# A change to a kernel

A Trainium2 kernel in raw Bass. Each change is traced through the code before it is run; then its result is given, and at the end why.

## The inputs

From the reference program:

~~~python
kernel_name = 'mk_audio_tower_d2_tok_audfeat2048_r4_244dca'
~~~

The reference program's inputs, by name, type and shape:

~~~text
x: float32 [64, 375, 1]
L0_tok_W: float32 [512, 128]
L0_tok_b: float32 [512]
L0_attn_Wq: float32 [512, 512]
L0_attn_Wk: float32 [512, 512]
L0_attn_Wv: float32 [512, 512]
L0_attn_Wp: float32 [512, 512]
L0_ffn_router_w: float32 [512, 16]
L0_ffn_gate_w: float32 [16, 512, 192]
L0_ffn_up_w: float32 [16, 512, 192]
L0_ffn_down_w: float32 [16, 192, 512]
L1_attn_Wq: float32 [512, 512]
L1_attn_Wk: float32 [512, 128]
L1_attn_Wv: float32 [512, 128]
L1_attn_Wo: float32 [512, 512]
L1_ffn_SU_ug: float32 [512]
L1_ffn_SU_dp: float32 [2048]
L1_ffn_Wscale_ug: float32 [4096]
L1_ffn_Wscale_dp: float32 [512]
L1_ffn_W_up: float32 [2048, 512]
L1_ffn_W_gate: float32 [2048, 512]
L1_ffn_W_down: float32 [512, 2048]
~~~

## The kernel

This version passes the check below. Parts that the changes do not touch are left out, as marked.

~~~python
from contextlib import ExitStack
import concourse.bass as bass
from concourse import mybir
F32, F32R, BF16 = mybir.dt.float32, mybir.dt.float32r, mybir.dt.bfloat16
I8, I16 = mybir.dt.int8, mybir.dt.int16
ALU = mybir.AluOpType
ACT = mybir.ActivationFunctionType
AX = mybir.AxisListType.X
P = 128
TILES = 2
TOK = TILES * P
T = 4
C = 512
KC = C // P
HALF = P // 2
H, D = 16, 32
KV = 4
GRP = H // KV
QKV1 = C + 2 * KV * D
E, F = 16, 192
# ... lines 21 to 23 left out
UNITS = 3 * E // 2
PAIRS = E // 2
MOE_F32 = 4 * KC * GU + 2 * 3 * C
I = 2048
# ... lines 28 to 37 left out
    def mark(self, ins, tile=None):
        ins.then_inc(self.sem, 1)
        self.n += 1
        self.of = [self.n if tile in (None, t) else n for t, n in enumerate(self.of)]
    def settle(self, tile=None):
        self.eng.wait_ge(self.sem, self.n if tile is None else self.of[tile])
def tower(nc, patches, tok_w, tok_b, att_w, router, moe_gu, moe_dn, l1_w, vec_cols, ws_dp, ffn_w,
          down_w, consts, out):
    with ExitStack() as ctx:
        def sb(name, shape, dt=F32, scope=ctx):
            return scope.enter_context(nc.sbuf_tensor(f"s_{name}", shape, dt))
        def sem(name):
            return ctx.enter_context(nc.semaphore(name))
        bank = [ctx.enter_context(nc.psum_tensor(f"bank{i}", [P, 512], F32)) for i in range(8)]
        with ExitStack() as raw_scope:
            ffn_raw = sb("ffn_raw", [P, FC * FCH], F32, raw_scope)
        moe_raw = sb("moe_raw", [P, MOE_F32])
        with ExitStack() as tail_scope:
            prod0 = sb("prod0", [P, TILES, T, C], F32, tail_scope)
            sides = [sb(f"side{n}", [P, KC, C], BF16, tail_scope) for n in range(3)]
        with ExitStack() as tail_scope:
            w1_hi = sb("w1_hi", [P, KC, QKV1], F32R, tail_scope)
            w1_lo = sb("w1_lo", [P, KC, QKV1], F32R, tail_scope)
        sb("tail", [P, FC * FCH - MOE_F32])
        big_raw = sb("big_raw", [P, 4 * KC * C])
        with ExitStack() as raw_scope:
# ... lines 64 to 69 stand in the diff
        bias_row = sb("bias_row", [1, C])
        seen01 = sb("seen01", [P, 2])
        swap_f = sb("swap_f", [P, P])
        wsdp = sb("wsdp", [P, C])
        con = sb("con", [P, K_REP])
        ident = con[:, K_ID:K_ID + P]
        rev = sb("rev", [P, E])
        xt_hi = sb("xt_hi", [P, KC, TOK], F32R)
        xt_lo = sb("xt_lo", [P, KC, TOK], F32R)
# ... lines 79 to 81 left out
        rw_hi = sb("rw_hi", [P, KC, E], F32R)
# ... lines 83 to 85 left out
        sudp_c, wsu_c, wsg_c = (cols[:, KC + n * FC:KC + (n + 1) * FC] for n in range(3))
        stats = sb("stats", [P, TILES, 6])
        mv = sb("mv", [P, TILES, 2])
        vare = sb("vare", [P, TILES])
# ... lines 90 to 95 stand in the diff
        ld_gu = [sem(f"ld_gu{s}") for s in range(4)]
        ld_dn = [sem(f"ld_dn{s}") for s in range(2)]
        ld_l1, ld_down = sem("ld_l1"), sem("ld_down")
        ld_ffn = [sem(f"ld_ffn{g}") for g in range(4)]
# ... lines 100 to 105 left out
        q16_ready, k16_ready, v16_ready, g_ready = sem("q16_ready"), sem("k16_ready"), sem("v16_ready"), sem("g_ready")
# ... lines 107 to 109 left out
        tern_done, seen_ready, qk_done = sem("tern_done"), sem("seen_ready"), sem("qk_done")
# ... lines 111 to 118 left out
        guh_ready, gu_ready, dnh_ready, dn_ready = sem("guh_ready"), sem("gu_ready"), sem("dnh_ready"), sem("dn_ready")
        resth_ready, rest_ready = sem("resth_ready"), sem("rest_ready")
        gate_done, up_done, cb_done = sem("gate_done"), sem("up_done"), sem("cb_done")
        dn_done, fold_done = sem("dn_done"), sem("fold_done")
        silu_done, mul_done, h_raw, h_hi, h_ready = sem("silu_done"), sem("mul_done"), sem("h_raw"), sem("h_hi"), sem("h_ready")
        w1h_ready, w1_ready = sem("w1h_ready"), sem("w1_ready")
# ... lines 125 to 133 left out
        h_ready0, rw_hi_ready = sem("h_ready0"), sem("rw_hi_ready")
        o1h_ready, o1_ready = sem("o1h_ready"), sem("o1_ready")
        XT_BANK = (1, 2, 1, 2, 1)
        WARM, GAP, FILL = (18, 24), 20, 7
        UP_HALF = 0.5 + 2.0 ** -24
        A, B, L, M = {}, {}, {}, {}
        with ExitStack() as s:
# ... lines 141 to 144 left out
            with ExitStack() as s2:
                A["patches"] = sb("patches", [P, TOK], F32, s2)
                A["tok_w"] = sb("tok_w", [P, C], F32, s2)
                A["tern_p"] = sb("tern_p", [P, KC, C], F32R, s2)
                A["side"] = [sb(f"side{j}", [P, KC, C], BF16, s2) for j in range(3, 5)]
# ... lines 150 to 153 left out
                A["xn"] = sb("xn0", [P, TILES, C], F32, s2)
                A["z"] = sb("z0", [P, TILES, C], F32, s2)
                A["by_pos"] = A["z"][:, 0, 0:TOK]
# ... lines 157 to 166 left out
                A["sc"] = sb("sc0", [P, 4, TILES, T, H], F32, s2)
                A["sh"] = sb("sh0", [P, 6, TILES, H], F32, s2)
            with ExitStack() as s2:
                B["dn_hi"] = sb("dn_hi", [P, 3, C], F32R, s2)
                B["dn_lo"] = sb("dn_lo", [P, 3, C], F32R, s2)
                B["silu"] = [sb(f"silu{j}", [P, TOK], F32, s2) for j in range(2)]
                B["hm"] = [sb(f"hm{j}", [P, TOK], F32, s2) for j in range(4)]
                B["sel"] = sb("sel", [P, E, P // 2], F32R, s2)
                B["fold"] = sb("fold", [P, 2, C], F32, s2)
                B["ht_hi"] = [sb(f"ht_hi{j}", [P, 3, TOK], F32R, s2) for j in range(2)]
                B["ht_lo"] = [sb(f"ht_lo{j}", [P, 3, TOK], F32R, s2) for j in range(2)]
                B["top"] = sb("top", [P, 8, TILES, E], F32, s2)
                B["tops"] = sb("tops", [P, 6, TILES], F32, s2)
# ... lines 180 to 187 stand in the diff
            L["prod"] = sb("prod1", [P, TILES, T, C], F32, s)
            L["sc"] = sb("sc1", [P, 4, TILES, T, H], F32, s)
            L["sh"] = sb("sh1", [P, 3, TILES, H], F32, s)
            M["w_hi"] = [sb(f"f_hi{j}", [P, KC, 2 * P], F32R, s) for j in range(2)]
            M["w_lo"] = [sb(f"f_lo{j}", [P, KC, 2 * P], F32R, s) for j in range(2)]
            M["hads"] = sb("hads", [P, 2, KC, P], F32R, s)
        with ExitStack() as s:
            M["silu"] = [sb(f"fs{j}", [P, TOK], F32, s) for j in range(2)]
            M["h"] = [sb(f"fh{j}", [P, TOK], F32, s) for j in range(2)]
            M["h_hi"] = [sb(f"fhh{j}", [P, TOK], F32R, s) for j in range(4)]
            M["h_lo"] = [sb(f"fhl{j}", [P, TOK], F32R, s) for j in range(4)]
            M["a"] = sb("fa", [P, 2, TOK], F32, s)
            M["u"] = sb("u", [P, 4, TOK], F32, s)
            M["u_hi"] = [sb(f"u_hi{j}", [P, 4, TOK], F32R, s) for j in range(2)]
            with ExitStack() as s2:
                M["xn"] = sb("xn3", [P, TILES, C], F32, s2)
            M["u_lo"] = [sb(f"u_lo{j}", [P, 4, TOK], F32R, s) for j in range(2)]
            M["xf_hi"] = sb("xf_hi", [P, KC, TOK], F32R, s)
            M["xf_lo"] = sb("xf_lo", [P, KC, TOK], F32R, s)
        B["xn"] = prod0[:, 0, 0:TILES, :]
        att_raw = [big_raw[:, m * KC * C:(m + 1) * KC * C].rearrange("p (k n) -> p k n", k=KC) for m in range(4)]
        down_raw = big_raw[:, :].rearrange("p (f n) -> p f n", f=FC)
        qkv1_raw = l1_raw[:, 0:KC * QKV1].rearrange("p (k n) -> p k n", k=KC)
        o1_raw = l1_raw[:, KC * QKV1:].rearrange("p (k n) -> p k n", k=KC)
# ... lines 212 to 218 left out
        def side_of(m, n):
            at = 2 * m + n if m < 3 else n
            if at < 5:
                return (sides + A["side"])[at][:]
# ... lines 223 to 234 left out
        def half_of(ap, i):
            return ap[:, 2 * i:2 * i + 2, :]
# ... lines 237 to 245 left out
        fold16 = key16[:, TILES * T * C:TILES * T * (C + C // 2)].rearrange("p (g d) -> p g d", d=D // 2)
        def heads(ap):
            return ap.rearrange("p (h d) -> p h d", h=H)
        def over_d(ap):
            return ap.unsqueeze(2).to_broadcast([P, H, D])
# ... lines 251 to 253 left out
        def tb(t, n):
            return bank[4 * t + n]
        def gate_bank(n):
            return bank[(1, 2, 3)[n % 3]]
        def up_bank(n):
            return bank[(5, 6, 7)[n % 3]]
        def cb_of(n):
            return (bank[0][:, 0:TOK], bank[0][:, TOK:2 * TOK], bank[4][:, 0:TOK])[n] if n < 3 \
                else up_bank(n)[:, TOK:2 * TOK]
        def tern_bank(k):
            return bank[(0, 4, 2, 6)[k]]
        @block.sync
        def _(sp):
# ... lines 267 to 273 left out
            sp.dma_start(cols[:], vec_cols).then_inc(ld_small, 16)
            sp.dma_start(router_raw[:], router).then_inc(ld_small, 16)
# ... lines 276 to 278 left out
            for n, (ready, moved) in enumerate(((k16_ready, k_swapped), (v16_ready, v_swapped))):
# ... lines 280 to 287 left out
            sp.dma_start(wsdp[:], ws_dp.to_broadcast([P, C])).then_inc(ld_small, 16)
# ... lines 289 to 291 left out
            for p in range(2, PAIRS):
                for e in (2 * p, 2 * p + 1):
                    sp.wait_ge(gu_ready, e - 3)
# ... lines 295 to 298 left out
            sp.wait_ge(gu_ready, E)
# ... lines 300 to 312 left out
        def _(pool):
            def rsqrt(n):
                for t in range(TILES):
                    pool.wait_ge(var_ready, TILES * n + t + 1)
                    pool.tensor_tensor(rstd[:, t:t + 1], vare[:, t:t + 1], neg_half[:], ALU.pow).then_inc(rstd_ready, 1)
            pool.memset(neg_half[:], -0.5).then_inc(pool_con, 1)
            pool.memset(onesf[:], 1.0).then_inc(con_ready, 1)
# ... lines 320 to 324 left out
            pool.tensor_copy(had[:], con[:, K_H:K_H + P]).then_inc(con_ready, 1)
            for j in range(2):
                pool.tensor_copy(swap_f[:, j * HALF:(j + 1) * HALF], ident[:, (1 - j) * HALF:(2 - j) * HALF]
                                 ).then_inc(con_ready, 1)
# ... lines 329 to 334 stand in the diff
            pool.tensor_tensor(rw_lo[:], router_raw[:], rw_hi[:].bitcast(F32), ALU.subtract).then_inc(rw_ready, 1)
            rsqrt(1)
            pool.wait_ge(h_ready0, 2)
            pool.memset(B["ct_hi"][:].bitcast(F32), 0.0).then_inc(ct_clear, 1)
            pool.memset(B["ct_lo"][:].bitcast(F32), 0.0).then_inc(ct_clear, 1)
            rsqrt(2)
            pool.wait_ge(ld_small, 48)
# ... lines 342 to 348 left out
        def _(act):
# ... lines 350 to 358 left out
            def side(m, n):
                act.wait_ge(half_ready, m + 1)
                if m == 3:
                    act.wait_ge(qkv0_done, TILES)
                act.activation(side_of(m, n), att_raw[m], ACT.Sign, bias=A["half"][:, m, n:n + 1]).then_inc(side_done, 1)
            def exp(n, src, dst):
                act.wait_ge(arg_ready, n + 1)
                act.activation(dst, src, ACT.Exp).then_inc(exp_done, 1)
            def xt_high(n):
                t = n % TILES
                act.wait_ge(xnt_done, n + 1)
                act.copy(xt_hi[:, :, t * P:(t + 1) * P], tb(t, XT_BANK[n // 2])[:].rearrange("p (k n) -> p k n", k=KC)
                         ).then_inc(xt_hi_ready, 1)
            def main_high(e):
                act.wait_ge(ld_gu[e % 4], 16 * (e // 4 + 1))
                if e >= 2:
                    act.wait_ge(up_done, unit_of(e - 2) + 1)
                act.copy(B["gu_hi"][e % 2][:], main_of(e)).then_inc(guh_ready, 1)
            def rest_high(e):
                act.wait_ge(ld_gu[e % 4], 16 * (e // 4 + 1))
                if e >= 2:
                    act.wait_ge(up_done, e // 2 * 3)
                act.copy(rest_part("rest_hi", e, 0), rest_of(e, 0))
                act.copy(rest_part("rest_hi", e, 1), rest_of(e, 1)).then_inc(resth_ready, 1)
# ... lines 383 to 400 stand in the diff
            act.copy(A["gx"][:, :, :, 1, :], bank[1][:, 0:2 * TILES * H].rearrange("p (m a h) -> p m a h", m=2, a=TILES)
# ... lines 402 to 414 stand in the diff
                act.wait_ge(ld_dn[p % 2], 16 * (p // 2 + 1))
                if p >= 1:
                    act.wait_ge(dn_done, p)
                act.copy(B["dn_hi"][:], moe_dn_raw(p)).then_inc(dnh_ready, 1)
            def gate_silu(n):
# ... lines 420 to 422 left out
                act.activation(B["silu"][n % 2][:], gate_bank(n)[:, 0:TOK], ACT.Silu).then_inc(silu_done, 1)
            def hidden_high(n):
# ... lines 425 to 428 left out
                act.copy(B["ht_hi"][p % 2][:, part, :], B["hm"][n % 4][:]).then_inc(h_hi, 1)
            def w1_high(k):
                if k == 0:
                    act.wait_ge(ld_l1, 16)
                act.copy(w1_hi[:, k, :], qkv1_raw[:, k, :]).then_inc(w1h_ready, 1)
            xt_high(2)
            xt_high(3)
            act.wait_ge(h_ready0, 2)
            act.copy(B["sel"][:], ident[:, 0:E].unsqueeze(2).to_broadcast([P, E, P // 2])).then_inc(sel_ready, 1)
            exp(1, B["top"][:, 0], B["top"][:, 1])
# ... lines 439 to 446 left out
            act.copy(B["ct_hi"][0:E, :], bank[0][0:E, 0:TOK]).then_inc(cth_ready, 1)
            rest_high(2)
            rest_high(3)
# ... lines 450 to 459 left out
            for p in range(2, PAIRS):
                rest_high(2 * p)
                rest_high(2 * p + 1)
                hidden_high(3 * p - 1)
                gate_silu(3 * p)
                if p + 1 < PAIRS:
                    main_high(2 * p + 2)
# ... lines 467 to 472 stand in the diff
                    main_high(2 * p + 3)
# ... lines 474 to 481 stand in the diff
            def f_high(f):
                if f % 4 == 0:
                    act.wait_ge(ld_ffn[f // 4], 16)
# ... lines 485 to 500 stand in the diff
                act.wait_ge(xf_done, n + 1)
                act.activation(M["xf_hi"][:, 2 * n:2 * n + 2, :], tb(n, 2)[:].rearrange("p (k n) -> p k n", k=2),
                               ACT.Copy, scale=float(C) ** -0.5).then_inc(xfh_ready, 1)
            def wd_high(c):
# ... lines 505 to 508 left out
                act.copy(wd_hi[:, c % 4, :], down_raw[:, c, :]).then_inc(wdh_ready, 1)
            def u_high(g):
                if g >= 2:
                    act.wait_ge(down_done, 4 * (g - 1))
                for i in range(2):
                    act.wait_ge(u_raw, 2 * g + i + 1)
                    act.copy(half_of(M["u_hi"][g % 2], i), half_of(M["u"], i)).then_inc(u_hi, 1)
            for f in range(FC):
                j = f % 2
                act.wait_ge(fg_done, f + 1)
                act.activation(M["silu"][j][:], tb(j, 0)[:, 0:TOK], ACT.Silu, scale=wsg_c[:, f:f + 1]
                               ).then_inc(fsilu, 1)
                if f + 2 < FC:
                    f_high(f + 2)
# ... lines 523 to 527 left out
                act.copy(M["h_hi"][f % 4][:], M["h"][j][:]).then_inc(fh_hi, 1)
                for c in wd_of(f):
                    wd_high(c)
                if f % 4 == 3:
# ... lines 532 to 534 left out
                    act.copy(M["a"][:], tb(0, 3)[:].rearrange("p (i n) -> p i n", i=2)).then_inc(hd_copied, 1)
# ... lines 536 to 541 left out
        def _(pe):
            def transposes(n, src, t):
                pe.wait_ge(xn_ready, n + 1 if n < 6 else n - 1)
                for k in range(KC):
                    last = pe.transpose(tb(t, XT_BANK[n // 2])[:, k * P:(k + 1) * P], src[:, t, k * P:(k + 1) * P], ident)
                last.then_inc(xnt_done, 1)
# ... lines 548 to 561 left out
                return xt_hi[:, k, t * P:(t + 1) * P], xt_lo[:, k, t * P:(t + 1) * P]
            def warm_up(n, spare_bank, count):
                pe.wait_ge(pe_wake, n)
                keep_warm(spare_bank, count)
            def keep_warm(spare_bank, count):
# ... lines 567 to 575 stand in the diff
                pe.matmul(tb(t, 0)[:], A["by_pos"][:, t * P:(t + 1) * P], A["tok_w"][:], start=True, stop=True
                          ).then_inc(emb_done, 1)
            def weight_total(m, dst):
                if m == 2:
                    pe.wait_ge(abs2_done, 1)
                else:
                    pe.wait_ge(abs_done, m + 1 if m < 2 else m)
                pe.matmul(dst, onesf[:], A["asum"][:, m:m + 1], start=True, stop=True).then_inc(tot_done, 1)
# ... lines 584 to 589 left out
                    last.then_inc(qkv0_done, 1)
            def quantised_transposes(t):
                pe.wait_ge(qx_ready, t + 1)
                ps = tb(t, 1)[:].bitcast(BF16)
# ... lines 594 to 605 stand in the diff
            project(0, 0, 1)
            project(0, 1, 1)
            weight_total(2, bank[3][:, 0:1])
            for n in range(2):
                for t in range(TILES):
                    project(1, n, t)
            pe.wait_ge(half_ready, 3)
            for n in range(2):
# ... lines 614 to 619 stand in the diff
            pe.wait_ge(q16_ready, TILES)
            pe.wait_ge(k16_ready, TILES)
            pe.wait_ge(side_done, 8)
            for k in range(KC):
# ... lines 624 to 626 left out
            warm_up(1, bank[3], WARM[0])
            pe.wait_ge(tern_ready, KC)
            for t in range(TILES):
                transposes(t, A["xn"], t)
                keep_warm(bank[3], FILL)
# ... lines 632 to 636 left out
                if t == 0:
                    keep_warm(bank[3], GAP)
            def router_high(t):
                high_products(bank[4][:, t * E:(t + 1) * E], t, lambda k: rw_hi[:, k, :], lambda k: rw_lo[:, k, :])
            def router_low(t):
                return low_products(bank[4][:, t * E:(t + 1) * E], t, lambda k: rw_hi[:, k, :])
            transposes(2, B["xn"], 0)
            keep_warm(bank[3], GAP)
            transposes(3, B["xn"], 1)
# ... lines 646 to 664 left out
            def unit(n, with_combine=True):
                p, part = n // 3, n % 3
                if part < 2:
                    pe.wait_ge(gu_ready, 2 * p + part + 1)
# ... lines 669 to 673 left out
                if n == 0:
                    for up in range(2):
                        for k in range(KC):
                            w_hi, w_lo = half_weights(n, k, up)
                            dst = (up_bank if up else gate_bank)(n)[:, 0:TOK]
# ... lines 679 to 682 left out
                    for up, done in ((0, gate_done), (1, up_done)):
                        for k in range(KC):
                            w_hi, w_lo = half_weights(n, k, up)
                            last = pe.matmul((up_bank if up else gate_bank)(n)[:, 0:TOK], w_hi, xt_lo[:, k, :],
# ... lines 687 to 689 left out
                for up, done in ((0, gate_done), (1, up_done)):
                    dst = (up_bank if up else gate_bank)(n)[:, 0:TOK]
# ... lines 692 to 715 left out
            for t in range(TILES):
                last = pe.transpose(bank[0][0:E, t * P:(t + 1) * P], B["top"][:, 7, t, :], ident)
# ... lines 718 to 726 left out
            for p in range(2, PAIRS):
                unit(3 * p)
                dn(p - 1)
                unit(3 * p + 1)
# ... lines 731 to 744 stand in the diff
                pe.matmul(tb(t, 0)[:, 0:2 * KV * D], swap_f[:], L["kv"][:, t, :], start=True, stop=True
                          ).then_inc(swap1_done, 1)
            def values(t):
                keys = 2 * t + 2
                pe.wait_ge(q1_ready, t + 1)
                for s in range(keys):
                    pe.wait_ge(val_ready, 2 * t + s + 1)
                    for k in range(KC):
                        last = pe.matmul(tb(t, 2)[:, k * P:(k + 1) * P], L["prod"][:, t, s, k * P:(k + 1) * P], ident,
                                         start=(s == 0 and k == 0), stop=(s == keys - 1 and k == KC - 1))
                last.then_inc(xnt_done, 1)
# ... lines 756 to 762 stand in the diff
                low_products(tb(t, 3)[:], t, lambda k: L["o_hi"][:, k, :]).then_inc(proj_done, 1)
            transposes(8, M["xn"], 0)
            keep_warm(bank[0], GAP)
            transposes(9, M["xn"], 1)
            keep_warm(bank[0], FILL)
            def half_transform(x, first):
                for i in range(KC):
                    dst = tb(i // 2, 2)[:, i % 2 * TOK:(i % 2 + 1) * TOK]
                    for k in range(KC):
                        sign = bin(i & k).count("1") % 2
# ... lines 773 to 781 left out
            def ffn_gu(f):
# ... lines 783 to 787 left out
                for n in range(2):
                    for k in range(KC):
                        if f == 0 and n == 0 and k % 2 == 0:
                            pe.wait_ge(xfh_ready, k // 2 + 1)
                        for w in ("w_hi", "w_lo"):
                            pe.matmul(tb(j, n)[:, 0:TOK], M[w][j][:, k, n * P:(n + 1) * P], M["xf_hi"][:, k, :],
                                      start=(w == "w_hi" and k == 0), stop=False)
                for n, done in ((0, fg_done), (1, fu_done)):
                    for k in range(KC):
                        if f == 0 and n == 0 and k % 2 == 0:
                            pe.wait_ge(xf_ready, k // 2 + 1)
                        last = pe.matmul(tb(j, n)[:, 0:TOK], M["w_hi"][j][:, k, n * P:(n + 1) * P], M["xf_lo"][:, k, :],
                                         start=False, stop=(k == KC - 1))
                    last.then_inc(done, 1)
            def rotate(f):
# ... lines 803 to 805 left out
                dst = tb(f % 2, 3)[:, f % 4 // 2 * TOK:(f % 4 // 2 + 1) * TOK]
# ... lines 807 to 834 left out
        def _(dve):
            o = Order(dve, dve_ord)
            def moments(t):
# ... lines 838 to 842 left out
                dve.tensor_scalar(vare[:, t:t + 1], mv[:, t, 1:2], LN_EPS, None, ALU.add).then_inc(var_ready, 1)
            def normalised(n, t, xn):
                dve.wait_ge(rstd_ready, TILES * n + t + 1)
                return dve.tensor_scalar(xn[:, t, :], h[:, t, :], mv[:, t, 0:1], rstd[:, t:t + 1],
                                         ALU.subtract, ALU.mult)
            def rounded(dst, src):
                return dve.tensor_scalar(dst, src, MAGIC, -MAGIC, ALU.add, ALU.add)
            def xt_low(n):
                t = n % TILES
                dve.wait_ge(xt_hi_ready, n + 1)
                dve.tensor_tensor(xt_lo[:, :, t * P:(t + 1) * P],
                                  tb(t, XT_BANK[n // 2])[:].rearrange("p (k n) -> p k n", k=KC),
                                  xt_hi[:, :, t * P:(t + 1) * P].bitcast(F32), ALU.subtract).then_inc(xt_ready, 1)
            def weight_scale(m, src):
                sw = A["sw"][:, m:m + 1]
                dve.wait_ge(tot_done, m + 1)
                o.mark(dve.tensor_scalar(sw, src, 1.0 / (C * C), Q_EPS, ALU.mult, ALU.max))
                o.settle()
                dve.tensor_scalar(A["half"][:, m, 0:1], sw, -UP_HALF, None, ALU.mult)
                dve.tensor_scalar(A["half"][:, m, 1:2], sw, UP_HALF, None, ALU.mult).then_inc(half_ready, 1)
# ... lines 863 to 870 left out
            def embedded(t):
                dve.wait_ge(emb_done, t + 1)
                o.mark(dve.tensor_tensor(h[:, t, :], tb(t, 0)[:], bias[:], ALU.add), t)
            def token_scale(t):
                o.settle(t)
                o.mark(dve.tensor_reduce(am[:, 0, t:t + 1], A["xn"][:, t, :], AX, ALU.max, apply_absolute_value=True), t)
# ... lines 877 to 880 left out
            def token_round(t):
                o.settle(t)
                o.mark(dve.tensor_scalar(z[:, t, :], A["xn"][:, t, :], am[:, 2, t:t + 1], MAGIC, ALU.mult, ALU.add), t)
                o.settle(t)
                dve.tensor_scalar(A["qx"][:, t, :], z[:, t, :], -MAGIC, None, ALU.add).then_inc(qx_ready, 1)
            def transposed_out(t):
                dve.wait_ge(qxt_done, t + 1)
                dve.tensor_copy(A["qxt"][:, t, :, :], tb(t, 1)[:].bitcast(BF16)[:, 0:C].rearrange("p (k n) -> p k n", k=KC)
                                ).then_inc(qxt_ready, 1)
            embedded(0)
            moments(0)
# ... lines 892 to 905 stand in the diff
            def largest(m, t):
                dve.wait_ge(qkv0_done, 2 * m + t + 1)
                o.mark(dve.tensor_reduce(am3[:, m, t, :], heads(tb(t, (0, 2, 3)[m])[:]), AX, ALU.max,
                                         apply_absolute_value=True))
# ... lines 910 to 924 left out
                for t in range(TILES):
                    dve.tensor_tensor(heads(A["qkv"][m][:, t, :]), heads(tb(t, (0, 2, 3)[m])[:]), over_d(f3[:, m, t, :]),
                                      ALU.mult).then_inc(done, 1)
            def key_products(c, keys):
# ... lines 929 to 952 stand in the diff
            def over_keys(ap):
                return ap.rearrange("p t s h -> p t h s")
            def softmax_arg(sc, sh):
                o.settle()
                o.mark(dve.tensor_reduce(sh[:, 0], over_keys(sc[:, 1]), AX, ALU.max))
                o.settle()
                dve.tensor_tensor(sc[:, 2], sc[:, 1], over_s(sh[:, 0]), ALU.subtract).then_inc(arg_ready, 1)
            def sum_values(prod, dst, t):
                o.settle(t)
# ... lines 962 to 976 stand in the diff
                return A["gx"][:, m].rearrange("p a c h -> p (a c) h").unsqueeze(1).to_broadcast([P, TILES, T, H])
            dve.wait_ge(gx_ready, 2)
            o.mark(dve.tensor_tensor(sc[:, 2], sc[:, 0], gx(0), ALU.mult))
            o.settle()
            o.mark(dve.tensor_tensor(sc[:, 1], sc[:, 2], over_s(sh[:, 5]), ALU.mult))
            softmax_arg(sc, sh)
            dve.wait_ge(exp_done, 1)
            o.mark(dve.tensor_reduce(sh[:, 1], over_keys(sc[:, 3]), AX, ALU.add))
            o.mark(dve.tensor_scalar(sc[:, 1], sc[:, 3], 127.0, MAGIC, ALU.mult, ALU.add))
            o.settle()
            o.mark(dve.tensor_scalar(sh[:, 2], sh[:, 1], 127.0, None, ALU.mult))
            o.mark(dve.scalar_tensor_tensor(sc[:, 0], sc[:, 1], -MAGIC, gx(1), ALU.add, ALU.mult))
# ... lines 989 to 991 left out
            o.mark(dve.tensor_tensor(sc[:, 3], sc[:, 0], over_s(sh[:, 3]), ALU.mult))
            o.settle()
            y, prod = A["xn"], prod0
            for t in range(TILES):
                for c, vals in enumerate((v16, A["swapped"][1])):
                    dve.wait_ge(*((v_swapped, 32) if c else (v16_ready, TILES)))
                    w = sc[:, 3, t].rearrange("p (a c) h -> p a c h", c=2)[:, :, c, :].unsqueeze(3).to_broadcast([P, TILES, H, D])
# ... lines 999 to 1004 left out
                a, a8 = am3[:, :, t], k16
# ... lines 1006 to 1019 left out
            for t in range(TILES):
# ... lines 1021 to 1025 left out
                else:
                    normalised(1, 0, B["xn"]).then_inc(xn_ready, 1)
# ... lines 1028 to 1036 left out
                dve.scalar_tensor_tensor(h[:, t, :], q16[:, t, :], m[:, 3], h[:, t, :], ALU.mult, ALU.add
# ... lines 1038 to 1041 left out
            normalised(1, 1, B["xn"]).then_inc(xn_ready, 1)
            xt_low(3)
            def main_low(e):
                dve.wait_ge(guh_ready, e + 1)
                dve.tensor_tensor(B["gu_lo"][e % 2][:], main_of(e), B["gu_hi"][e % 2][:].bitcast(F32), ALU.subtract
                                  ).then_inc(gu_ready, 1)
            def rest_low(p):
                dve.wait_ge(resth_ready, 2 * p + 2)
                for j in range(2):
                    for up in range(2):
                        last = dve.tensor_tensor(rest_part("rest_lo", 2 * p + j, up), rest_of(2 * p + j, up),
                                                 rest_part("rest_hi", 2 * p + j, up).bitcast(F32), ALU.subtract)
                last.then_inc(rest_ready, 1)
            def dn_low(p):
                dve.wait_ge(dnh_ready, p + 1)
                dve.tensor_tensor(B["dn_lo"][:], moe_dn_raw(p), B["dn_hi"][:].bitcast(F32), ALU.subtract
# ... lines 1058 to 1065 left out
            scores = bank[4][:, 0:TILES * E].rearrange("p (t e) -> p t e", t=TILES)
            o.mark(dve.tensor_reduce(tops[:, 0, :], scores, AX, ALU.max))
            o.settle()
            dve.tensor_tensor(top[:, 0], scores, over_e(tops[:, 0, :]), ALU.subtract).then_inc(arg_ready, 1)
# ... lines 1070 to 1078 left out
                o.mark(dve.tensor_reduce(tops[:, 3, :], top[:, 3], AX, ALU.max))
                o.settle()
                o.mark(dve.tensor_tensor(top[:, 4 + n], top[:, 3], over_e(tops[:, 3, :]), ALU.is_equal))
                o.settle()
# ... lines 1083 to 1090 stand in the diff
            o.settle()
            o.mark(dve.reciprocal(tops[:, 5, :], tops[:, 4, :]))
            o.mark(dve.tensor_tensor(top[:, 6], prob, top[:, 5], ALU.mult))
            o.settle()
            dve.tensor_tensor(top[:, 7], top[:, 6], over_e(tops[:, 5, :]), ALU.mult).then_inc(comb_ready, 1)
            def gate_up(n):
                dve.wait_ge(silu_done, n + 1)
                dve.wait_ge(up_done, n + 1)
# ... lines 1099 to 1102 left out
                dve.tensor_tensor(B["hm"][n % 4][:], up_bank(n)[:, 0:TOK], B["silu"][n % 2][:], ALU.mult
# ... lines 1104 to 1109 left out
            def hidden_low(n):
                p, part = n // 3, n % 3
                dve.wait_ge(h_hi, n + 1)
                dve.tensor_tensor(B["ht_lo"][p % 2][:, part, :], B["hm"][n % 4][:],
                                  B["ht_hi"][p % 2][:, part, :].bitcast(F32), ALU.subtract).then_inc(h_ready, 1)
            def w1_low(k):
                dve.wait_ge(w1h_ready, k + 1)
                dve.tensor_tensor(w1_lo[:, k, :], qkv1_raw[:, k, :], w1_hi[:, k, :].bitcast(F32), ALU.subtract
                                  ).then_inc(w1_ready, 1)
# ... lines 1119 to 1121 left out
            def fold_even(g):
# ... lines 1123 to 1126 left out
                o.mark(dve.tensor_tensor(fold, s0, s2, ALU.add))
                o.mark(dve.tensor_tensor(s2, s0, s2, ALU.subtract))
            def fold_odd(g):
                s0, s1, s2, s3 = fold_of(g)
                o.settle()
                o.mark(dve.tensor_tensor(s0, s1, s3, ALU.add))
                o.mark(dve.tensor_tensor(s3, s1, s3, ALU.subtract))
            def fold_sums(g):
                s0, s1, s2, s3 = fold_of(g)
                o.settle()
                o.mark(dve.tensor_tensor(s1, fold, s0, ALU.subtract))
                o.mark(dve.tensor_tensor(s0, fold, s0, ALU.add))
            def fold_rest(g):
                s0, s1, s2, s3 = fold_of(g)
                o.settle()
                o.mark(dve.tensor_tensor(fold, s2, s3, ALU.add))
                o.mark(dve.tensor_tensor(s3, s2, s3, ALU.subtract))
                o.settle()
# ... lines 1145 to 1150 stand in the diff
            dve.wait_ge(cth_ready, 1)
            dve.tensor_tensor(B["ct_lo"][0:E, :], bank[0][0:E, 0:TOK], B["ct_hi"][0:E, :].bitcast(F32), ALU.subtract
                              ).then_inc(ct_ready, 1)
            gate_up(2)
# ... lines 1155 to 1162 left out
            main_low(4)
# ... lines 1164 to 1166 left out
            main_low(5)
# ... lines 1168 to 1172 left out
            for p in range(2, PAIRS):
# ... lines 1174 to 1177 left out
                if p + 1 < PAIRS:
                    main_low(2 * p + 2)
                hidden_low(3 * p)
                fold_piece(p - 1)
                if p == PAIRS - 1:
# ... lines 1183 to 1188 stand in the diff
                if p + 1 < PAIRS:
                    main_low(2 * p + 3)
                hidden_low(3 * p + 1)
                gate_up(3 * p + 2)
                weighted(3 * p + 2)
            hidden_low(UNITS - 1)
            o.settle()
            dve.sem_inc(fold_done, 1)
            for t in range(TILES):
# ... lines 1198 to 1202 left out
                o.mark(dve.tensor_tensor(h[:, t, :], tb(t, 0)[:], h[:, t, :], ALU.add), t)
                if t == 1:
                    normalised(2, 0, L["xn"]).then_inc(xn_ready, 1)
                moments(t)
# ... lines 1207 to 1214 stand in the diff
                                  ).then_inc(fw_ready, 1)
            f_low(0)
            def grouped(ap):
                return ap.rearrange("p (g r d) -> p g r d", g=KV, r=GRP)
            def keys_of(t, s, part):
                kv = tb(s // 2, 0) if s % 2 else L["kv"][:, s // 2]
                return kv[:, part * KV * D:(part + 1) * KV * D].rearrange("p (g d) -> p g d", g=KV) \
                    .unsqueeze(2).to_broadcast([P, KV, GRP, D])
            sc, sh, prod = L["sc"], L["sh"], L["prod"]
            def products(t):
                for s in range(2 * t + 2):
# ... lines 1226 to 1230 left out
                    o.mark(dve.tensor_tensor(grouped(prod[:, t, s, :]), keys_of(t, s, 0), grouped(L["q"][:, t, :]), ALU.mult), t)
            def weights(t):
                n = 2 * t + 2
                o.settle(t)
                o.mark(dve.tensor_reduce(sc[:, 0, t, 0:n], prod[:, t, 0:n].rearrange("p s (h d) -> p s h d", h=H), AX, ALU.add), t)
                o.settle(t)
                own = sc[:, 0, t, n - 1, :]
                o.mark(dve.tensor_scalar(own, own, seen01[:, 0:1], seen01[:, 1:2], ALU.mult, ALU.add), t)
                def by_head(i):
                    return sc[:, i, t, 0:n].rearrange("p s h -> p h s")
# ... lines 1241 to 1245 left out
                dve.tensor_tensor(sc[:, 2, t, 0:n], sc[:, 0, t, 0:n], over_n(sh[:, 0, t]), ALU.subtract).then_inc(arg_ready, 1)
                dve.sem_inc(pe_wake, 1)
                dve.wait_ge(exp_done, 3 + t)
                o.mark(dve.tensor_reduce(sh[:, 1, t], by_head(3), AX, ALU.add), t)
# ... lines 1250 to 1252 left out
                o.mark(dve.tensor_tensor(sc[:, 1, t, 0:n], sc[:, 3, t, 0:n], over_n(sh[:, 2, t]), ALU.mult), t)
                o.settle(t)
            def weighted_values(t):
                for s in range(2 * t + 2):
                    w = sc[:, 1, t, s, :].rearrange("p (g r) -> p g r", g=KV).unsqueeze(3).to_broadcast([P, KV, GRP, D])
# ... lines 1258 to 1266 left out
            def added(t):
                dve.wait_ge(proj_done, 3 + t)
                o.mark(dve.tensor_tensor(h[:, t, :], tb(t, 3)[:], h[:, t, :], ALU.add), t)
# ... lines 1270 to 1273 left out
            normalised(3, 0, M["xn"]).then_inc(xn_ready, 1)
# ... lines 1275 to 1277 left out
            dve.wait_ge(ld_small, 48)
            o.mark(dve.scalar_tensor_tensor(wsu_c, wsu_c, float(I) ** -0.5, sudp_c, ALU.mult, ALU.mult))
            xt_low(8)
            normalised(3, 1, M["xn"]).then_inc(xn_ready, 1)
            xt_low(9)
            for n in range(2):
                dve.wait_ge(xfh_ready, n + 1)
                dve.scalar_tensor_tensor(M["xf_lo"][:, 2 * n:2 * n + 2, :], tb(n, 2)[:].rearrange("p (k n) -> p k n", k=2),
                                         float(C) ** -0.5, M["xf_hi"][:, 2 * n:2 * n + 2, :].bitcast(F32),
                                         ALU.mult, ALU.subtract).then_inc(xf_ready, 1)
            def within_pairs(g):
# ... lines 1289 to 1291 left out
                o.mark(dve.tensor_tensor(half_rotated[:, 0:2], M["a"][:], odd, ALU.add))
                dve.tensor_tensor(half_rotated[:, 2:4], M["a"][:], odd, ALU.subtract).then_inc(hd_read, 1)
            def across_pairs(g):
# ... lines 1295 to 1298 left out
                for i, op in enumerate((ALU.add, ALU.subtract)):
                    dve.tensor_tensor(half_of(M["u"], i), every_other(half_rotated, 0), every_other(half_rotated, 1),
                                      op).then_inc(u_raw, 1)
            def u_low(g):
                for i in range(2):
                    dve.wait_ge(u_hi, 2 * g + i + 1)
                    dve.tensor_tensor(half_of(M["u_lo"][g % 2], i), half_of(M["u"], i),
                                      half_of(M["u_hi"][g % 2], i).bitcast(F32), ALU.subtract).then_inc(u_ready, 1)
            def wd_low(c):
                dve.wait_ge(wdh_ready, c + 1)
                dve.tensor_tensor(wd_lo[:, c % 4, :], down_raw[:, c, :], wd_hi[:, c % 4, :].bitcast(F32),
                                  ALU.subtract).then_inc(wd_ready, 1)
            o.settle()
            for f in range(FC):
# ... lines 1313 to 1315 left out
                dve.scalar_tensor_tensor(M["h"][j][:], tb(j, 1)[:, 0:TOK], wsu_c[:, f:f + 1], M["silu"][j][:],
# ... lines 1317 to 1320 left out
                dve.tensor_tensor(M["h_lo"][f % 4][:], M["h"][j][:], M["h_hi"][f % 4][:].bitcast(F32), ALU.subtract
# ... lines 1322 to 1333 left out
            for t in range(TILES):
# ... lines 1335 to 1338 left out
                dve.tensor_tensor(h[:, t, :], y, h[:, t, :], ALU.add).then_inc(out_ready, 1)
            dve.wait_ge(out_ready, TILES)
def _tables(np):
# ... lines 1342 to 1344 left out
    bits = np.array([[bin(a & b).count("1") for b in range(P)] for a in range(P)])
# ... lines 1346 to 1353 left out
def kernel(**inputs):
# ... lines 1355 to 1363 left out
    arrays = {
        "patches": np.stack([x[:, P // 2 * n:P // 2 * n + P] for n in range(T)], 1).reshape(TOK, P).T,
# ... lines 1366 to 1396 left out
    return r.results[0]["out"].reshape(TOK // T, T, C)
~~~

## The check

Each version is built for the chip and then run in the instruction-level simulator with its race detector on. The run must end, and the outputs must be finite and agree with the reference within bounds. A version can fail by a data race, a semaphore race, a deadlock, NaN or inf, wrong values, a read of memory that it has not written, or a refusal by the build. The simulator fills memory that was never written with NaN and refuses most reads of bytes that still belong to an earlier tile.

## Change 1, to the kernel above

~~~diff
--- before.py
+++ after.py
@@ -64,6 +64,10 @@
             wd_hi = sb("wd_hi", [P, 4, C], F32R, raw_scope)
             wd_lo = sb("wd_lo", [P, 4, C], F32R, raw_scope)
             half_rotated = sb("half_rotated", [P, 4, TOK], F32, raw_scope)
+        with ExitStack() as raw_scope:
+            o1_hi = sb("o1_hi", [P, KC, C], F32R, raw_scope)
+            sb("o1_between", [P, KC * (QKV1 - C)], F32, raw_scope)
+            o1_lo = sb("o1_lo", [P, KC, C], F32R, raw_scope)
         l1_raw = sb("l1_raw", [P, KC * QKV1 + KC * C])
         h = sb("h", [P, TILES, C])
         bias = sb("bias", [P, C])
@@ -90,6 +94,7 @@
         rstd = sb("rstd", [P, TILES])
         router_raw = sb("router_raw", [P, KC, E])
         neg_half = sb("neg_half", [P, 1])
+        spare1 = sb("spare1", [P, 1])
         onesf = sb("onesf", [P, P])
         ld_in, ld_bias, ld_con, ld_small = sem("ld_in"), sem("ld_bias"), sem("ld_con"), sem("ld_small")
         ld_att = [sem(f"ld_att{m}") for m in range(4)]
@@ -180,8 +185,8 @@
                 B["ct_hi"] = sb("ct_hi", [P, TOK], F32R, s2)
                 B["ct_lo"] = sb("ct_lo", [P, TOK], F32R, s2)
         with ExitStack() as s:
-            L["o_hi"] = sb("o1_hi", [P, KC, C], F32R, s)
-            L["o_lo"] = sb("o1_lo", [P, KC, C], F32R, s)
+            L["o_hi"], L["o_lo"] = o1_hi, o1_lo
+            sb("before_xn2", [P, 2 * KC * C], F32, s)
             L["xn"] = sb("xn2", [P, TILES, C], F32, s)
             L["q"] = sb("q1", [P, TILES, C], F32, s)
             L["kv"] = sb("kv1", [P, TILES, 2 * KV * D], F32, s)
@@ -329,6 +334,8 @@
             pool.wait_ge(k16_ready, TILES)
             for e in range(2):
                 pool.wait_ge(guh_ready, e + 1)
+                if e == 1:
+                    pool.wait_ge(qk_done, 3)
                 pool.tensor_tensor(B["gu_lo"][e][:], main_of(e), B["gu_hi"][e][:].bitcast(F32), ALU.subtract
                                    ).then_inc(gu_ready, 1)
             pool.wait_ge(rw_hi_ready, 1)
@@ -383,18 +390,16 @@
             act.wait_ge(bias_done, 1)
             act.copy(bias[:], bank[7][:]).then_inc(bias_ready, 1)
             abs_sum(0)
-            for n in range(2):
-                side(0, n)
             abs_sum(1)
-            for n in range(2):
-                side(1, n)
+            for m in range(2):
+                for n in range(2):
+                    side(m, n)
             act.wait_ge(qx_ready, 2)
             for n in range(2):
                 side(2, n)
             main_high(0)
             main_high(1)
             abs_sum(3)
-            rest_high(0)
             act.wait_ge(g_ready, 3)
             act.copy(A["gx"][:, :, :, 0, :], A["g3"][:, 1:3]).then_inc(gx_ready, 1)
             act.wait_ge(scl_done, 1)
@@ -402,13 +407,14 @@
                      ).then_inc(gx_ready, 1)
             for n in range(2):
                 side(3, n)
-            rest_high(1)
-            act.wait_ge(ld_small, 32)
-            act.copy(rw_hi[:], router_raw[:]).then_inc(rw_hi_ready, 1)
             for k in range(KC):
                 act.wait_ge(tern_done, k + 1)
                 act.copy(A["tern_p"][:, k, :], tern_bank(k)[:]).then_inc(tern_ready, 1)
             exp(0, A["sc"][:, 2], A["sc"][:, 3])
+            rest_high(0)
+            rest_high(1)
+            act.wait_ge(ld_small, 32)
+            act.copy(rw_hi[:], router_raw[:]).then_inc(rw_hi_ready, 1)
             xt_high(0)
             xt_high(1)
             def dn_high(p):
@@ -467,6 +473,10 @@
                 hidden_high(3 * p)
                 if p < 2 + KC:
                     w1_high(p - 2)
+                else:
+                    act.wait_ge(w1_ready, KC)
+                    i = p - 2 - KC
+                    act.copy(half_of(L["o_hi"], i), half_of(o1_raw, i)).then_inc(o1h_ready, 1)
                 dn_high(p)
                 gate_silu(3 * p + 1)
                 if p + 1 < PAIRS:
@@ -474,8 +484,7 @@
                 hidden_high(3 * p + 1)
                 gate_silu(3 * p + 2)
             hidden_high(UNITS - 1)
-            act.wait_ge(up_done, UNITS)
-            act.copy(L["o_hi"][:], o1_raw).then_inc(o1h_ready, 1)
+            act.activation(spare1[:], neg_half[:], ACT.Exp)
             xt_high(4)
             xt_high(5)
             act.wait_ge(dn_done, PAIRS)
@@ -485,16 +494,23 @@
                 if f >= 2:
                     act.wait_ge(fu_done, f - 1)
                 act.copy(M["w_hi"][f % 2][:], ffn_chunk_raw(f)).then_inc(fwh_ready, 1)
-            for t in range(TILES):
-                f_high(t)
+            def kv_out(t):
                 act.wait_ge(qkv1_done, 2 * t + 1)
                 act.copy(L["kv"][:, t, :], tb(t, 3)[:, 0:2 * KV * D]).then_inc(kv1_ready, 1)
+            def q_out(t):
                 act.wait_ge(qkv1_done, 2 * t + 2)
                 act.activation(L["q"][:, t, :], tb(t, 2)[:], ACT.Copy, scale=float(D) ** -0.5).then_inc(q1_ready, 1)
-            for t in range(TILES):
-                n = 2 * t + 2
-                exp(2 + t, L["sc"][:, 2, t, 0:n], L["sc"][:, 3, t, 0:n])
-                xt_high(6 + t)
+            kv_out(0)
+            f_high(0)
+            q_out(0)
+            kv_out(1)
+            exp(2, L["sc"][:, 2, 0, 0:2], L["sc"][:, 3, 0, 0:2])
+            q_out(1)
+            f_high(1)
+            xt_high(6)
+            exp(3, L["sc"][:, 2, 1, 0:4], L["sc"][:, 3, 1, 0:4])
+            act.activation(spare1[:], neg_half[:], ACT.Silu)
+            xt_high(7)
             xt_high(8)
             xt_high(9)
             for n in range(2):
@@ -567,9 +583,15 @@
                 for _ in range(count):
                     pe.matmul(spare_bank[:, 0:TOK].rearrange("p (i n) -> p i n", i=2), had[:],
                               had[:].unsqueeze(1).to_broadcast([P, 2, P]), start=True, stop=True)
+            def early_warm(count, spare_bank=bank[6]):
+                ones_b = onesf[:].bitcast(BF16)
+                for _ in range(count):
+                    pe.matmul(spare_bank[:, 0:TOK], ones_b[:, 0:P], ones_b[:, 0:TOK], start=True, stop=True)
             pe.wait_ge(con_ready, 1)
+            early_warm(5)
             pe.wait_ge(ld_bias, 16)
             pe.matmul(bank[7][:], onesf[0:1, :], bias_row[:], start=True, stop=True).then_inc(bias_done, 1)
+            early_warm(2)
             pe.wait_ge(ld_tok, 16)
             pe.wait_ge(by_pos_ready, 1)
             for t in range(TILES):
@@ -594,12 +616,16 @@
                 for k in range(KC):
                     last = pe.transpose(ps[:, k * P:(k + 1) * P], A["qx"][:, t, k * P:(k + 1) * P], ident_b[:])
                 last.then_inc(qxt_done, 1)
+            early_warm(26)
             weight_total(0, bank[3][:, 0:1])
+            early_warm(16)
+            weight_total(1, bank[7][:, 0:1])
             pe.wait_ge(con_ready, 6)
             quantised_transposes(0)
-            weight_total(1, bank[7][:, 0:1])
+            early_warm(4)
             pe.wait_ge(qxt_ready, 1)
             project(0, 0, 0)
+            early_warm(8)
             project(0, 1, 0)
             quantised_transposes(1)
             pe.wait_ge(qxt_ready, 2)
@@ -614,6 +640,7 @@
                 for t in range(TILES):
                     project(2, n, t)
             weight_total(3, bank[5][:, 0:1])
+            early_warm(8, bank[1])
             pe.wait_ge(g_ready, 3)
             pe.matmul(bank[1][:, 0:2 * TILES * H], swap_f[:], A["g3"][:, 1:3].rearrange("p m a h -> p (m a h)"),
                       start=True, stop=True).then_inc(scl_done, 1)
@@ -731,14 +758,15 @@
                 unit(3 * p + 2)
             dn(PAIRS - 1)
             warm_up(2, bank[3], WARM[1])
-            for t in range(TILES):
-                transposes(4 + t, L["xn"], t)
-            keep_warm(bank[3], FILL)
+            transposes(4, L["xn"], 0)
+            keep_warm(bank[3], 5)
             pe.wait_ge(w1_ready, KC)
             for t in range(TILES):
                 for dst, a, b in ((tb(t, 3)[:, 0:QKV1 - C], C, QKV1), (tb(t, 2)[:], 0, C)):
                     pe.wait_ge(xt_hi_ready, 5 + t)
                     high_products(dst, t, lambda k: w1_hi[:, k, a:b], lambda k: w1_lo[:, k, a:b])
+                    if (t, a) == (0, C):
+                        transposes(5, L["xn"], 1)
                     pe.wait_ge(xt_ready, 5 + t)
                     low_products(dst, t, lambda k: w1_hi[:, k, a:b]).then_inc(qkv1_done, 1)
                 pe.wait_ge(kv1_ready, t + 1)
@@ -756,7 +784,7 @@
             for t in range(TILES):
                 warm_up(3 + t, bank[1], 3 + 5 * t)
                 values(t)
-                pe.wait_ge(o1_ready, 1)
+                pe.wait_ge(o1_ready, 2)
                 pe.wait_ge(xt_hi_ready, 7 + t)
                 high_products(tb(t, 3)[:], t, lambda k: L["o_hi"][:, k, :], lambda k: L["o_lo"][:, k, :])
                 pe.wait_ge(xt_ready, 7 + t)
@@ -892,14 +920,14 @@
             embedded(1)
             o.mark(normalised(0, 0, A["xn"]), 0)
             moments(1)
+            weight_scale(0, bank[3][:, 0:1])
             token_scale(0)
             token_round(0)
-            weight_scale(0, bank[3][:, 0:1])
+            weight_scale(1, bank[7][:, 0:1])
             o.mark(normalised(0, 1, A["xn"]), 1)
+            transposed_out(0)
             token_scale(1)
-            transposed_out(0)
             token_round(1)
-            weight_scale(1, bank[7][:, 0:1])
             sc, sh = A["sc"], A["sh"]
             am3, g3, f3, c3 = A["am3"], A["g3"], A["f3"], A["c3"]
             q16, k16, v16 = A["qkv"]
@@ -929,24 +957,22 @@
                 dve.tensor_tensor(prod16[:, :, :, c, :], keys[:].unsqueeze(1).to_broadcast([P, TILES, TILES, C]),
                                   q16[:].unsqueeze(2).to_broadcast([P, TILES, TILES, C]), ALU.mult
                                   ).then_inc(qk_done, 1)
-            largest(0, 0)
             transposed_out(1)
             dve.wait_ge(ld_att[2], 16)
             dve.tensor_reduce(A["asum"][:, 2:3], big_raw[:, 2 * KC * C:3 * KC * C], AX, ALU.add, apply_absolute_value=True
                               ).then_inc(abs2_done, 1)
+            largest(0, 0)
+            weight_scale(2, bank[3][:, 0:1])
             largest(0, 1)
-            weight_scale(2, bank[3][:, 0:1])
             head_scales(0)
             head_round(0, q16_ready)
             largest(1, 0)
             largest(1, 1)
             head_scales(1)
             head_round(1, k16_ready)
-            dve.wait_ge(q16_ready, TILES)
-            dve.wait_ge(k16_ready, TILES)
-            key_products(0, k16)
             largest(2, 0)
             largest(2, 1)
+            weight_scale(3, bank[5][:, 0:1])
             head_scales(2)
             head_round(2, v16_ready)
             o.mark(dve.tensor_scalar(sh[:, 5], g3[:, 0], float(D) ** -0.5, None, ALU.mult))
@@ -962,15 +988,17 @@
                 o.mark(dve.tensor_tensor(prod[:, t, 0:2, :], prod[:, t, 0:2, :], prod[:, t, 2:4, :], ALU.add), t)
                 o.settle(t)
                 return dve.tensor_tensor(dst[:, t, :], prod[:, t, 0, :], prod[:, t, 1, :], ALU.add)
-            weight_scale(3, bank[5][:, 0:1])
+            dve.wait_ge(q16_ready, TILES)
+            dve.wait_ge(k16_ready, TILES)
+            key_products(0, k16)
             for n, by in enumerate((0.5, 0.5 / 127.0)):
                 o.mark(dve.tensor_scalar(A["swp"][:, n:n + 1], A["sw"][:, 3:4], by, None, ALU.mult))
             dve.wait_ge(k_swapped, 32)
             key_products(1, A["swapped"][0])
             dve.wait_ge(qk_done, 2)
             two = prod16.rearrange("p t a c (h d) -> p (t a c h) d", h=H)
-            o.mark(dve.tensor_tensor(fold16, two[:, :, 0:D // 2], two[:, :, D // 2:D], ALU.add))
-            o.settle()
+            dve.tensor_tensor(fold16, two[:, :, 0:D // 2], two[:, :, D // 2:D], ALU.add).then_inc(qk_done, 1)
+            dve.wait_ge(qk_done, 3)
             o.mark(dve.tensor_reduce(sc[:, 0].rearrange("p t s h -> p (t s h)"), fold16, AX, ALU.add))
             o.settle()
             def gx(m):
@@ -1083,8 +1111,6 @@
             pick(prob, 0)
             o.mark(dve.scalar_tensor_tensor(top[:, 6], top[:, 4], -2.0, prob, ALU.mult, ALU.add))
             o.settle()
-            dve.wait_ge(gu_ready, 2)
-            main_low(2)
             pick(top[:, 6], 1)
             o.mark(dve.tensor_tensor(tops[:, 4, :], tops[:, 1, :], tops[:, 2, :], ALU.add))
             o.mark(dve.tensor_tensor(top[:, 5], top[:, 4], top[:, 5], ALU.add))
@@ -1145,6 +1171,8 @@
                 o.mark(dve.tensor_copy(s2, fold))
             def fold_piece(g):
                 (fold_even, fold_odd, fold_sums, fold_rest)[g % 4](g)
+            dve.wait_ge(gu_ready, 2)
+            main_low(2)
             gate_up(0)
             gate_up(1)
             main_low(3)
@@ -1183,6 +1211,11 @@
                     fold_piece(p)
                 if p < 2 + KC:
                     w1_low(p - 2)
+                else:
+                    i = p - 2 - KC
+                    dve.wait_ge(o1h_ready, i + 1)
+                    dve.tensor_tensor(half_of(L["o_lo"], i), half_of(o1_raw, i), half_of(L["o_hi"], i).bitcast(F32),
+                                      ALU.subtract).then_inc(o1_ready, 1)
                 dn_low(p)
                 gate_up(3 * p + 1)
                 weighted(3 * p + 1)
@@ -1207,8 +1240,6 @@
             normalised(2, 1, L["xn"]).then_inc(xn_ready, 1)
             xt_low(4)
             xt_low(5)
-            dve.wait_ge(o1h_ready, 1)
-            dve.tensor_tensor(L["o_lo"][:], o1_raw, L["o_hi"][:].bitcast(F32), ALU.subtract).then_inc(o1_ready, 1)
             def f_low(f):
                 dve.wait_ge(fwh_ready, f + 1)
                 dve.tensor_tensor(M["w_lo"][f % 2][:], ffn_chunk_raw(f), M["w_hi"][f % 2][:].bitcast(F32), ALU.subtract
~~~

### Trace

1. Hunks in order.
 - o1_hi, o1_between, o1_lo go into a closed scope just ahead of l1_raw. spare1 [P,1] is new. L's old o slots become the filler before_xn2.
 - Pool: qk_done ≥ 3 before gu_lo[1].
 - ACT: sides after both abs_sums; rest_high(0), rest_high(1) and rw_hi move after exp(0); o1_hi is copied in halves at p = 6, 7; two dummy activations on spare1; the kv/q/exp/f_high order changes.
 - PE: early_warm on banks 6 and 1; weight_total(1) earlier; transposes(5) inside the first kv group; o1_ready ≥ 2.
 - DVE: weight_scale, largest, key_products, main_low(2) reordered; fold16 on qk_done; o1_lo in halves.

2. Layout of the o1 overlay. KC=4, C=512, QKV1=768, so l1_raw is 3072+2048 = 5120 words. o1_hi is 0..2048, the filler 4·256 = 1024 reaches 3072, o1_lo is 3072..5120. Thus o1_hi lies on qkv1_raw and o1_lo exactly on o1_raw. wd_hi, wd_lo, half_rotated (2048+2048+1024) share the same 5120 words.

3. Does the o1_hi copy destroy qkv1_raw too early? PAIRS = 8. At p=2..5 `w1_high(p - 2)` and w1_low(0..3) run; at p=6 the branch has `act.wait_ge(w1_ready, KC)`, with i=0, and p=7 gives i=1. w1_ready reaches 4 when DVE's last read of qkv1_raw is complete, and that read itself waited for w1_high(3). Closed. ACT at p=6 stands after hidden_high(18), which consumes DVE work of p=6, so the wait cannot close a cycle.

4. Is the o1_lo write over o1_raw safe? DVE waits `o1h_ready, i + 1`, so ACT has read half i. ACT's half 1 lies in words 4096..5120, apart from half 0's write. Input and output have identical addresses and order, so each element is read before it is replaced. PE's `o1_ready, 2` takes both halves, and o1_ready follows o1h_ready.

5. Does FFN use of wd_hi or half_rotated overwrite o1 while PE reads it? wd_high runs after `act.wait_ge(fg_done, f + 1)`. ffn_gu comes after both o1 projections on PE, and the Trainium skill states that matmuls complete in program order. wd_lo follows wdh_ready. half_rotated follows M["a"], copied later still.

6. The removed `act.wait_ge(up_done, UNITS)` protected B memory under the old o slots, which nothing now writes from L. before_xn2 is 2·2048 words, so xn2 and everything after keep their offsets. f_high(0) now follows kv_out(0)'s `qkv1_done` ≥ 1, after every unit on PE.

7. spare1 and neg_half. The first reader on ACT comes after hidden_high(23). Its chain goes back through xt_high(2), transposes, xn_ready and rstd_ready to Pool, whose pow read neg_half. Both outputs are finite and unread. Growth is one small column.

8. early_warm. onesf bitcast to BF16 is [P,256]; slices 128 and 256 fit, bf16 on both operands, output 256 columns in one bank. con_ready ≥ 1 covers the onesf memset. Bank 6 has no reader before project(1), later on PE. Bank 1: transposed_out(0) read it before `qxt_ready`, which PE waited on. Finite values; the later scl matmul starts afresh.

9. weight_total(1) before the transposes: it needs abs_done 2, and ACT now runs abs_sum(1) right after abs_sum(0), without waiting for half_ready. DVE weight_scale(0), (1) take tot_done 1, 2; token_round(0) stands before weight_scale(1), and PE reaches weight_total(1) without qx. No cycle. bank[7] was read by ACT's bias copy before abs_sum. bank[3] is rewritten by weight_total(2) after abs2_done, behind weight_scale(0) on DVE.

10. weight_scale(2) before largest(0,1): tot_done 3 needs project(0,1,1) and abs2_done, already issued ahead of largest(0,0). weight_scale(3) after largest(2,1): tot_done 4 needs abs_done 3, from ACT after side(2). PE waits for g_ready only afterwards. Closed.

11. side(3) may now overlap key_products(0), but key_products(1), writing the c = 1 part of prod16 beside key_products(0)'s c = 0 part, stood after weight_scale(3) before too, and side(3) writes `sides[0]` and `sides[1]`. Pool's wait for 3 needs nothing Pool does later: k_swapped comes from SP, q16/k16 from DVE. ACT delays rest_high and rw_hi until exp(0), which waits on arg_ready 1, and that chain uses no rest or router value.

12. main_low(2) later: `dve.wait_ge(gu_ready, 2)` moved with it, so Pool's increments stay ordered ahead. Its guh_ready 3 could be met before comb_ready in the old order, so main_high(2) is ahead of the ct copy. gate_up(0) follows.

13. transposes(5) inside the open group. The group is in bank 3, the transposes in tb(1,1) = bank 5, so no zero region is shared. xn_ready 6 comes from normalised(2,1), ahead of xt_low(4) on DVE. xt_high(5) writes columns 128..255 of xt_hi while PE reads 0..127. xt_ready 5 is awaited after, with xt_low(4) needing only xt_high(4). No cycle.

14. ACT order kv0, f0, q0, kv1, exp(2), q1, f1, xt6, exp(3), xt7. f_low(0) waits for fwh_ready 1, given after qkv1_done 1, which needs only xt_low(4). exp(2) needs arg_ready 3 from weights(0), whose inputs are q_out(0), kv_out(0) and swap1_done 1. Would DVE ask for q1_ready 2 or fwh_ready 2 before weights(0)? That would deadlock. The call sequence of products, weights and f_low(1) is left out; the printed functions for tile 0 need neither. values(0) takes q1_ready 1, so xt_high(6) is reachable; bank 6 is kept until q1_ready 2.

15. Weighing. The riskiest new access is the o1_hi copy over qkv1_raw, closed by `act.wait_ge(w1_ready, KC)`; the in-place o1_lo is closed by `dve.wait_ge(o1h_ready, i + 1)`. The one open place is the unprinted DVE call order against exp(2) ahead of q_out(1). No printed line shows a fault, so a pass is expected, with a deadlock as the chief alternative.

Verdict before the run: it passes the check (chance of passing: 80 in 100).

### Result

The version passed the check. It also gave the right result on a Trainium2 chip.

## Why change 1 passed

A near version failed with a data race:

~~~text
PsumBankConflict: PSUM bank conflict (core 0): PE WRITE(bank6) and the earlier DVE READ(bank6) both use PSUM bank 6, partitions 0-31, and nothing orders them: the earlier instruction is DVE instruction #55 and engine PE is only synchronized with DVE instructions through #38.
Prior Instruction I-2887 : DVE TensorTensor out=[dt.int16@s_k16_set+512:[[1024, 128], [1, 512]]] in=[dt.float32@bank6_set:[[512, 128], [1, 512]], dt.float32@s_f3_set+48:[[96, 128], [1, 16], [0, 32]]] op=AluOpType.mult  update:S[k16_ready]++1
[cut]
~~~

From that version to this one:

~~~diff
--- before.py
+++ after.py
@@ -187,4 +187,5 @@
         with ExitStack() as s:
             L["o_hi"], L["o_lo"] = o1_hi, o1_lo
+            sb("before_xn2", [P, 2 * KC * C], F32, s)
             L["xn"] = sb("xn2", [P, TILES, C], F32, s)
             L["q"] = sb("q1", [P, TILES, C], F32, s)
@@ -583,8 +584,8 @@
                     pe.matmul(spare_bank[:, 0:TOK].rearrange("p (i n) -> p i n", i=2), had[:],
                               had[:].unsqueeze(1).to_broadcast([P, 2, P]), start=True, stop=True)
-            def early_warm(count):
+            def early_warm(count, spare_bank=bank[6]):
                 ones_b = onesf[:].bitcast(BF16)
                 for _ in range(count):
-                    pe.matmul(bank[6][:, 0:TOK], ones_b[:, 0:P], ones_b[:, 0:TOK], start=True, stop=True)
+                    pe.matmul(spare_bank[:, 0:TOK], ones_b[:, 0:P], ones_b[:, 0:TOK], start=True, stop=True)
             pe.wait_ge(con_ready, 1)
             early_warm(5)
@@ -640,5 +641,5 @@
                     project(2, n, t)
             weight_total(3, bank[5][:, 0:1])
-            early_warm(8)
+            early_warm(8, bank[1])
             pe.wait_ge(g_ready, 3)
             pe.matmul(bank[1][:, 0:2 * TILES * H], swap_f[:], A["g3"][:, 1:3].rearrange("p m a h -> p (m a h)"),
~~~

The easiest place to break was `early_warm(8, bank[1])`, issued just after `weight_total(3, bank[5][:, 0:1])` and ahead of `pe.wait_ge(g_ready, 3)`. Its matmuls need a bank whose last reader PE has already waited for. The last earlier reader of bank 1 in the printed lines is `transposed_out(0)`, which increments `qxt_ready`; PE passed `pe.wait_ge(qxt_ready, 1)` before `project(0, 0, 0)`.

The near version wrote these eight fillers into bank 6. The message names the pair: a PE write of bank 6 against DVE #55, the multiply reading `bank6_set` and updating `k16_ready`. That is m = 1, t = 1: `tb(1, 2)` is bank 6, the output offset is 512 and the f3 offset (1·2+1)·16 = 48. PE knew DVE only through #38, likely its `half_ready` 3 wait. The lines that differ on PE are the `spare_bank` parameter and `bank[1]`, which take the eight fillers off bank 6; the other difference, the SBUF filler `before_xn2`, touches no PSUM. The next PE use of bank 6 is in lines left out; ACT's read of `tern_bank(k)` suggests that it is the `for k in range(KC)` loop, which stands after `pe.wait_ge(k16_ready, TILES)`.

The deciding rule, in the message and in the Trainium skill's PSUM page, is that two engines on one bank and quadrant must be ordered.

The trace in hindsight. The forecast was right. Step 8 decided it: it checked both filler banks, placing bank 6 before `project(1)` and tying bank 1 to `transposed_out(0)` and `qxt_ready`. It did not spell out that bank 6 would be unsafe at the later call, where the k multiply may still be reading. Step 15 ranked the `o1_hi` copy as riskiest; that is also closed, by `act.wait_ge(w1_ready, KC)`. Step 14 left the DVE call order open because lines are left out, and step 12 inferred the place of `main_high(2)` from the old order; the pass settles both as no deadlock.

To carry over. When filler matmuls are added to PE, find the last reader of the bank they overwrite and the PE wait, earlier in the stream, that covers that read; a bank safe for early fillers may be unsafe for later ones.
